# A change to a kernel

A Trainium2 kernel in Tile. Each change is traced through the code before it is run; then its result is given, and at the end why.

## The inputs

From the reference program:

~~~python
kernel_name = 'mk_adj_resnorm_d2_adj_64_36567a'
def setup_inputs(seed: int = 0):
    np.random.seed(seed)
    _w = jnp.asarray
    def _rec_inputs():
        import jax
        import jax.numpy as jnp
        _gk = jax.random.key(seed)
        x = -0.0002928 + 1 * jax.random.normal(jax.random.fold_in(_gk, 1), (8, 2048, 64), jnp.float32)
        _w = (1.0 + jnp.arange(2048, dtype=jnp.float32)) ** -0.5
        _w = _w / _w.mean()
        _pij = jnp.clip(0.00390625 * _w[:, None] * _w[None, :], 0.0, 1.0)
        _a = jax.random.uniform(jax.random.fold_in(_gk, 2), (2048, 2048)) < _pij
        _a = jnp.logical_or(_a, jnp.swapaxes(_a, -1, -2))
        _a = jnp.logical_or(_a, jnp.eye(2048, dtype=bool))
        _af = _a.astype(jnp.float32)
        _af = _af / jnp.maximum(_af.sum(-1, keepdims=True), 1.0)
        adj = _af
        return x, adj
    x, adj = _rec_inputs()
    def _L0_gnn_setup():
        import jax, jax.numpy as jnp
        import numpy as np
        key = jax.random.key(seed)
        ks = jax.random.split(key, 5)
        B, N, IN, OUT, K, D = (32, 2048, 64, 64, 3, 16)
        x = jax.random.normal(ks[0], (B, N, IN), dtype=jnp.float32)
        A = jax.random.uniform(ks[1], (N, N), dtype=jnp.float32)
        A = A / jnp.sum(A, axis=-1, keepdims=True)
        embedding = jax.random.normal(ks[2], (N, D), dtype=jnp.float32) * 0.3
        weight = jax.random.normal(ks[3], (D, K, IN, OUT), dtype=jnp.float32) * 0.1
        bias = jax.random.normal(ks[4], (D, OUT), dtype=jnp.float32) * 0.1
        return {'x': x, 'A': A, 'embedding': embedding, 'weight': weight, 'bias': bias}
    _L0_gnn_all = _L0_gnn_setup()
    _L0_gnn_in = {k: v for k, v in _L0_gnn_all.items() if k in ('embedding', 'weight', 'bias', )}
    del _L0_gnn_all
    def _L1_gnn_setup():
        import jax, jax.numpy as jnp
        import numpy as np
        CHEB_K = 3
        EMBED_DIM = 16
        DIM_IN = 64
        DIM_OUT = 64
        key = jax.random.key(seed)
        k1, k2, k3, k4, k5 = jax.random.split(key, 5)
        B, N, C, D = (32, 2048, DIM_IN, EMBED_DIM)
        x = jax.random.normal(k1, (B, N, C), dtype=jnp.float32)
        node_embeddings = jax.random.normal(k2, (N, D), dtype=jnp.float32)
        lap = jax.random.normal(k3, (N, N), dtype=jnp.float32) / jnp.sqrt(jnp.float32(N))
        weights_pool = jax.random.normal(k4, (D, CHEB_K + 1, C, DIM_OUT), dtype=jnp.float32) * 0.05
        bias_pool = jax.random.normal(k5, (D, DIM_OUT), dtype=jnp.float32) * 0.05
        return {'x': x, 'node_embeddings': node_embeddings, 'lap': lap, 'weights_pool': weights_pool, 'bias_pool': bias_pool}
    _L1_gnn_all = _L1_gnn_setup()
    _L1_gnn_in = {k: v for k, v in _L1_gnn_all.items() if k in ('node_embeddings', 'weights_pool', 'bias_pool', )}
    del _L1_gnn_all
    return {
        "x": x,
        "adj": adj,
        "L0_gnn_embedding": _L0_gnn_in["embedding"],
        "L0_gnn_weight": _L0_gnn_in["weight"],
        "L0_gnn_bias": _L0_gnn_in["bias"],
        "L1_gnn_node_embeddings": _L1_gnn_in["node_embeddings"],
        "L1_gnn_weights_pool": _L1_gnn_in["weights_pool"],
        "L1_gnn_bias_pool": _L1_gnn_in["bias_pool"],
    }
~~~

## The kernel

This version passes the check below.

~~~python
from contextlib import ExitStack
import concourse.bass as bass
import concourse.tile as tile
from concourse import mybir
from concourse.masks import make_identity
from concourse._compat import with_exitstack
F32 = mybir.dt.float32
F32R = mybir.dt.float32r
AF = mybir.ActivationFunctionType
ALU = mybir.AluOpType
AX = mybir.AxisListType
P = 128
N = 2048
B = 8
C = 64
D = 16
NJ = N // P
BC = B * C
NB = 256
NBLK = N // NB
SB = NB // P
BQ = BC // P
GROUPS = NB * B // P
LN_EPS = 1e-5
V0 = C // 2
V1 = C // 4
class Pinned:
    def __init__(self, tc, engine):
        self._tc, self._engine = tc, engine
    def __getattr__(self, name):
        f = getattr(self._engine, name)
        def call(*args, **kwargs):
            return self._tc.keep_in_program_order(f(*args, **kwargs))
        return call
@with_exitstack
def two_graph_layers(ctx: ExitStack, tc: tile.TileContext, x, x_t, adj_b, layers, out):
    nc = tc.nc
    PSUM = bass.MemoryType.PSUM
    pe, dve, act, pool = (Pinned(tc, e) for e in (nc.tensor, nc.vector, nc.scalar, nc.gpsimd))
    sp = Pinned(tc, nc.sync)
    const = ctx.enter_context(tc.tile_pool(name="const", bufs=1))
    feat = ctx.enter_context(tc.tile_pool(name="feat", bufs=1))
    stream = ctx.enter_context(tc.tile_pool(name="stream", bufs=4))
    wgt = ctx.enter_context(tc.tile_pool(name="wgt", bufs=1))
    two = ctx.enter_context(tc.tile_pool(name="two", bufs=2))
    one = ctx.enter_context(tc.tile_pool(name="one", bufs=1))
    four = ctx.enter_context(tc.tile_pool(name="four", bufs=4))
    small = ctx.enter_context(tc.tile_pool(name="small", bufs=2))
    dram = ctx.enter_context(tc.tile_pool(name="dram", bufs=1, space=bass.MemoryType.DRAM))
    ps_acc = ctx.enter_context(tc.tile_pool(name="ps_acc", bufs=2, space=PSUM))
    ps_big = ctx.enter_context(tc.tile_pool(name="ps_big", bufs=2, space=PSUM))
    def heads(t):
        return t.rearrange("p (b c) -> p b c", b=B)
    def big(name):
        return ps_big.tile([P, 2, 512], F32, tag="big", name=name)
    def copy(i, dst, src, scale=None):
        if i % 2:
            act.activation(dst, src, AF.Copy, scale=scale or 1.0)
        elif scale:
            dve.tensor_scalar(dst, src, scale, None, op0=ALU.mult)
        else:
            dve.tensor_copy(dst, src)
    X = [None] * NJ
    U = [None] * NJ
    def new_x(j):
        X[j] = feat.tile([P, BC], F32, tag=f"x{j}", name=f"x{j}")
        return X[j]
    for j in range(NJ):
        act.dma_start(out=new_x(j), in_=x[j * P:(j + 1) * P, :])
    def halves(a, h, lo):
        dve.tensor_copy(h, a)
        dve.tensor_tensor(lo, a, h.bitcast(F32), op=ALU.subtract)
        return h.bitcast(F32), lo.bitcast(F32)
    raw = []
    for li, (emb_t, _, _, bias) in enumerate(layers):
        e = two.tile([P, NB], F32, tag="acc", name="eraw")
        pool.dma_start(out=e, in_=emb_t.rearrange("d (c n) -> (d c) n", c=NBLK))
        b = four.tile([D, C], F32, tag="f2k", name="braw")
        pool.dma_start(out=b, in_=bias)
        raw.append((e, b))
    ident = const.tile([P, P], F32, tag="ident", name="ident")
    make_identity(nc, ident)
    eps = const.tile([P, 1], F32, tag="eps", name="eps")
    nc.vector.memset(eps, LN_EPS)
    mask = const.tile([P, 4], F32, tag="mask", name="mask")
    e01 = [const.tile([P, 2, NB], F32R, tag=f"e01{i}", name=f"e01{i}") for i in range(2)]
    es = [const.tile([P, NB], F32R, tag=f"es{i}", name=f"es{i}") for i in range(2)]
    bst = [const.tile([P, C], F32R, tag=f"bst{i}", name=f"bst{i}") for i in range(2)]
    s1 = const.tile([P, N], F32R, tag="s1", name="s1")
    for t in (*e01, *bst, *es, s1):
        nc.gpsimd.memset(t.bitcast(F32), 0.0)
    cst = const.tile([P, NJ], F32, tag="cst", name="cst")
    inv = const.tile([P, NJ], F32, tag="inv", name="inv")
    estk = []
    for li, (e, b) in enumerate(raw):
        hl = one.tile([P, 2, NB], F32R, tag="sq", name="hl")
        eh = halves(e, hl[:, 0, :], hl[:, 1, :])
        hb = four.tile([D, 2, C], F32R, tag="f2k", name="hb")
        bh = halves(b, hb[:, 0, :], hb[:, 1, :])
        ed = dram.tile([4 * D, N], F32, tag=f"ed{li}", name=f"ed{li}")
        for q in range(4):
            pool.dma_start(out=ed[q * D:(q + 1) * D, :].rearrange("d (c n) -> (d c) n", c=NBLK), in_=eh[q % 2])
            pool.dma_start(out=bst[li][q * D:(q + 1) * D, :].bitcast(F32), in_=bh[q // 2])
        if li == 1:
            for q in range(4):
                pool.dma_start(out=s1[q * D:(q + 1) * D, :].bitcast(F32),
                               in_=ed[(q // 2) * D:(q // 2 + 1) * D, :])
        estk.append(ed)
    dve.tensor_reduce(mask, ident.rearrange("p (q n b) -> p n q b", q=4, n=4), AX.XY, ALU.add)
    wd = {k: [dram.tile([P, 8, P], F32, tag=f"wd{k}{c}", name=f"wd{k[0]}{k[1]}{c}") for c in range(v // 8)]
          for k, v in {(0, 0): V0, (0, 1): V1, (1, 0): V0, (1, 1): V0}.items()}
    raw_weights = {}
    def load_weights(li, kk, c):
        part = slice(8 * c, 8 * c + 8)
        a = one.tile([P, 8, P], F32, tag="wraw", name="wraw")
        act.dma_start(out=a, in_=layers[li][1][kk][:, part, :])
        third = None
        if kk == 0:
            third = one.tile([P, 8, C], F32, tag="wthird", name="wthird")
            act.dma_start(out=third, in_=layers[li][2][:, part, :])
        raw_weights[li, kk, c] = a, third
    def split_weights(li, kk, c):
        a, third = raw_weights.pop((li, kk, c))
        if kk == 0:
            dve.tensor_tensor(a[:, :, 0:C], a[:, :, 0:C], third, op=ALU.subtract)
        s = one.tile([P, 8, P], F32R, tag="wsplit", name="wsplit")
        dve.tensor_copy(s, a)
        for r in (32, 96):
            dve.tensor_tensor(s[r:r + 32, :, :], a[r:r + 32, :, :], s[r:r + 32, :, :].bitcast(F32),
                              op=ALU.subtract)
        pool.dma_start(out=wd[li, kk][c], in_=s.bitcast(F32))
    bxd = {(li, j): dram.tile([NB * B, C], F32, tag=f"bx{li}{j}", name=f"bx{li}{j}")
           for li in range(2) for j in range(NBLK)}
    pd = {(li, j): dram.tile([P, GROUPS * C], F32, tag=f"pd{li}{j}", name=f"pd{li}{j}")
          for li in range(2) for j in range(NBLK)}
    x1d = [dram.tile([NB * B, C], F32, tag=f"x1d{j}", name=f"x1d{j}") for j in range(NBLK)]
    cd = [dram.tile([2, SB, P], F32, tag=f"cd{j}", name=f"cd{j}") for j in range(NBLK)]
    def rows_of(t):
        return t.rearrange("(s p) o -> p s o", p=P)
    class Stage:
        def __init__(self, n, li, kk, j):
            self.n, self.li, self.kk, self.j = n, li, kk, j
            self.half = (li, kk) == (0, 1)
            self.units = C // 2 if self.half else C
            self.e01 = e01[n % 2]
            self.t = None
        def load_e(self):
            queue = pool if self.n == 0 else sp
            cols = slice(self.j * NB, (self.j + 1) * NB)
            for h in range(2):
                queue.dma_start(out=self.e01[64 * h:64 * h + 64, h, :].bitcast(F32), in_=estk[self.li][:, cols])
            if self.half:
                sp.dma_start(out=es[self.j % 2][0:4 * D, :].bitcast(F32), in_=estk[1][:, cols])
            if (self.li, self.kk) == (1, 1):
                self.c = two.tile([P, 2, NB], F32, tag="c", name="c")
                sp.dma_start(out=self.c, in_=cd[self.j].rearrange("k s p -> k (s p)").partition_broadcast(P))
        def load_acc(self):
            self.acc = two.tile([P, GROUPS, C], F32, tag="acc", name="acc")
            if self.kk == 0:
                pool.dma_start(out=self.acc, in_=rows_of(bxd[self.li, self.j]))
            else:
                sp.dma_start(out=self.acc, in_=pd[self.li, self.j].rearrange("p (s o) -> p s o", o=C))
        def features(self):
            if self.t is None:
                self.t = two.tile([P, NB, B], F32, tag="t", name="t")
            return self.t
        def load_xt(self):
            t = self.features()
            sp.dma_start(out=t[0:C, :, :], in_=x_t[:, self.j * NB:(self.j + 1) * NB, :])
        def bias(self):
            ps = big("pb")
            for s in range(SB):
                pe.matmul(ps[:, s, 0:C], self.e01[:, 0, s * P:(s + 1) * P], bst[self.li], start=True, stop=True)
            for s in range(SB):
                j = SB * self.j + s
                bx = four.tile([P, BC], F32, tag="f2k", name="bx")
                dve.tensor_tensor(heads(bx), heads(X[j]), ps[:, s, None, 0:C].to_broadcast([P, B, C]), op=ALU.add)
                rows = bxd[self.li, self.j].rearrange("(n b) o -> n b o", b=B)[s * P:(s + 1) * P]
                pool.dma_start(out=rows, in_=heads(bx))
        def weights(self, g):
            if g % 4 == 0:
                self.ws = two.tile([P, 8, P], F32R, tag="wst", name="wst")
                sp.dma_start(out=self.ws.bitcast(F32), in_=wd[self.li, self.kk][g // 4])
            if g == 0:
                room = wgt.tile([P, NB * C], F32, tag="w", name="w")
                self.room = room[:, NB * self.units:]
                self.w = room[:, 0:NB * self.units].rearrange("p (n o) -> p n o", n=NB)
            ps = big("pw")
            psv = ps.rearrange("p a (u n) -> p (a u) n", n=NB)
            for i in range(4):
                pe.matmul(psv[:, i, :], self.ws[:, 2 * (g % 4) + i // 2, :], self.e01[:, i % 2, :],
                          start=True, stop=True)
            copy(g if not self.half else 1, self.w[:, :, 4 * g:4 * g + 4], psv.rearrange("p u n -> p n u"))
        def apply(self, c):
            ps = big("po")
            s0 = 4 * c
            t = self.t.rearrange("p n b -> p (n b)")
            for s in range(4):
                for q in range(4):
                    n0 = (s0 + s) * 16 + 4 * q
                    rows, nodes = slice(n0 * B, n0 * B + 32), slice(n0, n0 + 4)
                    if self.half:
                        for h in range(2):
                            r = slice(64 * h, 64 * h + 64)
                            pe.matmul(ps[32 * q:32 * q + 32, h, s * P:(s + 1) * P], t[r, rows],
                                      self.w[r, nodes, :].rearrange("p n o -> p (n o)"), start=True, stop=True)
                    else:
                        psv = ps.rearrange("p a (s x) -> p (a s) x", s=2)
                        pe.matmul(psv[32 * q:32 * q + 32, s, :], t[:, rows],
                                  self.w[:, nodes, :].rearrange("p n o -> p (n o)"), start=True, stop=True)
            acc = self.acc[:, s0:s0 + 4, :]
            for i in range(4):
                if self.half:
                    for h in range(2):
                        dst = acc[:, :, 32 * h:32 * h + 32]
                        src = ps[:, h, :].rearrange("p (s n o) -> p s n o", s=4, n=4)[:, :, i, :]
                        dve.scalar_tensor_tensor(dst, src, mask[:, i:i + 1], dst, op0=ALU.mult, op1=ALU.add)
                else:
                    src = ps.rearrange("p a (s n o) -> p (a s) n o", s=2, n=4)[:, :, i, :]
                    dve.scalar_tensor_tensor(acc, src, mask[:, i:i + 1], acc, op0=ALU.mult, op1=ALU.add)
        def post(self, part, s0=0, s1=GROUPS):
            a = self.acc[:, s0:s1, :]
            flat = a.rearrange("p s o -> p (s o)")
            g = s1 - s0
            if self.kk == 0:
                if part == 0:
                    pool.dma_start(out=pd[self.li, self.j], in_=flat)
                return
            if part == 0:
                mean = small.tile([P, GROUPS], F32, tag="mean", name="mean")[:, 0:g]
                dve.tensor_reduce(mean, a, AX.X, ALU.add)
                dve.tensor_scalar(mean, mean, 1.0 / C, None, op0=ALU.mult)
                dve.tensor_tensor(a, a, mean[:, :, None].to_broadcast([P, g, C]), op=ALU.subtract)
                self.sq = one.tile([P, GROUPS, C], F32, tag="sq", name="sq")[:, 0:g, :]
                act.activation(self.sq.rearrange("p s o -> p (s o)"), flat, AF.Square)
            elif part == 1:
                dev = small.tile([P, GROUPS], F32, tag="dev", name="dev")[:, 0:g]
                dve.tensor_reduce(dev, self.sq, AX.X, ALU.add)
                act.activation(dev, dev, AF.Sqrt, bias=eps, scale=1.0 / C)
                self.dev = dev
            else:
                rstd = small.tile([P, GROUPS], F32, tag="rstd", name="rstd")[:, 0:g]
                dve.reciprocal(rstd, self.dev)
                dve.tensor_tensor(a, a, rstd[:, :, None].to_broadcast([P, g, C]), op=ALU.mult)
                if self.li == 1:
                    rows = slice(self.j * NB * B + s0 * P, self.j * NB * B + s1 * P)
                    sp.dma_start(out=rows_of(out[rows, :]), in_=a)
                    return
                pool.dma_start(out=rows_of(x1d[self.j]), in_=a)
                nodes = x1d[self.j].rearrange("(n b) o -> n (b o)", b=B)
                for s in range(SB):
                    pool.dma_start(out=new_x(SB * self.j + s), in_=nodes[s * P:(s + 1) * P, :])
        def turn(self, k, slabs):
            ps = big("pt")
            psv = ps.rearrange("p a (q n) -> p (a q) n", n=P)
            for s in range(SB):
                for q in range(BQ):
                    pe.transpose(psv[:, s * BQ + q, :], slabs[SB * self.j + s][:, q * P:(q + 1) * P], ident)
            t = self.features()
            for s in range(SB):
                for par in range(2):
                    src = psv[64 * par:64 * par + 64, s * BQ:(s + 1) * BQ, :]
                    copy(s, t[64 * k:64 * k + 64, s * P:(s + 1) * P, par::2], src.rearrange("p q n -> p n q"))
        def graph(self):
            if self.kk == 0:
                return [(self.product_u(), self.end_u)]
            v = (self.turned(U, self.adjacency()), self.end_v)
            return [v] if self.li == 0 else [v, (self.turned(X, self.softmax()), self.end_z)]
        def adjacency(self):
            a = None
            for m in range(NJ):
                if m % 4 == 0:
                    a = stream.tile([P, 4, NB], F32, tag="a", name="a")
                    sp.dma_start(out=a, in_=adj_b[self.j][:, m:m + 4, :])
                yield a[:, m % 4, :]
        def softmax(self):
            for m in range(NJ):
                yield self.p[m // 2][:, m % 2, :]
        def product_u(self):
            self.acc_u = ps_acc.tile([P, SB, BC], F32, tag="acc", name="pu")
            for m, a in enumerate(self.adjacency()):
                for s in range(SB):
                    pe.matmul(self.acc_u[:, s, :], a[:, s * P:(s + 1) * P], X[m],
                              start=(m == 0), stop=(m == NJ - 1))
                    yield 2
        def end_u(self):
            for s in range(SB):
                j = SB * self.j + s
                U[j] = feat.tile([P, BC], F32, tag=f"u{j}", name=f"u{j}")
                copy(s, U[j], self.acc_u[:, s, :])
        def turned(self, stationary, moving):
            self.acc_t = ps_acc.tile([P, BQ, NB], F32, tag="acc", name="pv")
            for m, a in enumerate(moving):
                for q in range(BQ):
                    pe.matmul(self.acc_t[:, q, :], stationary[m][:, q * P:(q + 1) * P], a,
                              start=(m == 0 and q % 2 == 0), stop=(m == NJ - 1 and q % 2 == 1))
                    yield 1
        def end_v(self):
            t = self.features()
            for h in range(2 if self.half else 1):
                for par in range(2):
                    src = self.acc_t[64 * par:64 * par + 64, :, :].rearrange("p q n -> p n q")
                    copy(1 - h, t[64 * h:64 * h + 64, :, par::2], src, 2.0)
        def end_z(self):
            t = self.features()
            for par in range(2):
                r = slice(64 * par, 64 * par + 64)
                dve.tensor_tensor(t[64:128, :, par::2], self.acc_t[r, :, :].rearrange("p q n -> p n q"),
                                  self.c[r, 1, :, None].to_broadcast([64, NB, BQ]), op=ALU.mult)
        def scores(self, c):
            ps = big("ps")
            for i in range(2):
                m = 2 * c + i
                pe.matmul(ps[:, 0, i * NB:(i + 1) * NB], s1[:, m * P:(m + 1) * P], self.e01[:, 0, :],
                          start=True, stop=True)
            p = four.tile([P, 2, NB], F32, tag="f2k", name="p")
            dve.scalar_tensor_tensor(p, ps[:, 0, :].rearrange("p (m n) -> p m n", m=2), 0.0,
                                     self.c[:, 0, None, :].to_broadcast([P, 2, NB]),
                                     op0=ALU.max, op1=ALU.subtract)
            act.activation(p.rearrange("p m n -> p (m n)"), p.rearrange("p m n -> p (m n)"), AF.Exp)
            self.p[c] = p
        def scores_of_rows(self, s, h):
            ps = big("pr")
            for i in range(2):
                at = (2 * h + i) * 512
                pe.matmul(ps[:, i, :], es[self.j % 2][:, s * P:(s + 1) * P], s1[:, at:at + 512],
                          start=True, stop=True)
            dve.tensor_scalar(self.room[:, s * N + h * 1024:s * N + (h + 1) * 1024],
                              ps.rearrange("p a x -> p (a x)"), 0.0, None, op0=ALU.max)
        def statistics(self, s):
            j = SB * self.j + s
            r = self.room[:, s * N:(s + 1) * N]
            dve.tensor_reduce(cst[:, j:j + 1], r, AX.X, ALU.max)
            low = small.tile([P, 1], F32, tag="low", name="low")
            dve.tensor_scalar(low, cst[:, j:j + 1], -1.0, None, op0=ALU.mult)
            total = small.tile([P, 1], F32, tag="total", name="total")
            act.activation(r, r, AF.Exp, bias=low, accum_out=total)
            dve.reciprocal(inv[:, j:j + 1], total)
        def store_c(self):
            for k, a in enumerate((cst, inv)):
                pool.dma_start(out=cd[self.j][k].rearrange("s p -> p s"),
                               in_=a[:, SB * self.j:SB * self.j + SB])
    later = [(0, 1, c) for c in range(V1 // 8)] + [(1, k, c) for k in range(2) for c in range(V0 // 8)]
    stages = [Stage(n, n // 16, n // 8 % 2, n % 8) for n in range(32)]
    stages[0].load_e()
    for c in range(V0 // 8):
        load_weights(0, 0, c)
        split_weights(0, 0, c)
    plans = [{} for _ in stages]
    def put(n, i, f, *args):
        plans[n].setdefault(i, []).append((f, args))
    def spread(n, first, last, jobs):
        for i, job in enumerate(jobs):
            put(n, first + (last - first) * i // max(len(jobs) - 1, 1), *job)
    for n, st in enumerate(stages):
        late = n < 24
        weights = [(st.weights, g) for g in range(st.units // 4)]
        if st.half:
            spread(n + 1, 2, 18, weights)
        elif late:
            spread(n + 1, 2, 36, weights)
        else:
            spread(n, 50 if n == 24 else 24, 124, weights)
        if n + 1 < len(stages):
            if st.kk == 0:
                put(n + 1, 4, st.turn, 1, U)
            at = 20 if st.half else 38 if late else 12
            for c in range(4):
                put(n + 1, at + c + (8 * (c // 2) if st.half else 0), st.apply, c)
            for k in range(3):
                put(n + 1, at + (14 if st.half else 6) + 4 * k, st.post, k)
            put(n, 54 if 8 < n < 16 else 44 if n < 25 else 30, stages[n + 1].load_e)
        if st.kk == 0:
            put(*((n, 30) if n else (1, 1)), st.bias)
            if st.li == 0:
                put(n, 20, st.load_xt)
            else:
                put(n, 50, st.turn, 0, X)
        put(*((n, 48) if n else (1, 26)), st.load_acc)
        if st.half:
            for s in range(SB):
                for h in range(2):
                    put(n + 1, 36 + 12 * s + 4 * h, st.scores_of_rows, s, h)
                put(n + 1, 44 + 12 * s, st.statistics, s)
            put(n + 1, 62, st.store_c)
        if (st.li, st.kk) == (1, 1):
            st.p = [None] * 8
            for c in range(8):
                put(n, 40 + 8 * c, st.scores, c)
        if n < len(later):
            put(*((n, 10) if n else (n, 50)), load_weights, *later[n])
            put(n + 1, 0, split_weights, *later[n])
    for n, st in enumerate(stages):
        done = 0
        todo = sorted(plans[n])
        def catch_up():
            while todo and todo[0] <= done:
                for f, args in plans[n][todo.pop(0)]:
                    f(*args)
        for product, end in st.graph():
            for k in product:
                done += k
                catch_up()
            end()
        done = 1000
        catch_up()
    for c in range(4):
        stages[-1].apply(c)
        for k in range(3):
            stages[-1].post(k, 4 * c, 4 * c + 4)
def kernel(x, adj, L0_gnn_embedding, L0_gnn_weight, L0_gnn_bias,
           L1_gnn_node_embeddings, L1_gnn_weights_pool, L1_gnn_bias_pool):
    import numpy as np
    import concourse.bacc as bacc
    from concourse.bass_utils import run_bass_kernel_spmd
    def laid(a, shape, order, flat):
        return np.ascontiguousarray(np.asarray(a).reshape(shape).transpose(order)).reshape(flat)
    def four_times(a):
        return np.ascontiguousarray(np.repeat(a[:, None], 4, axis=1)).reshape(P, *a.shape[2:])
    arrays = {
        "x": laid(x, (B, N, C), (1, 0, 2), (N, BC)),
        "x_t": laid(x, (B, N, C), (2, 1, 0), (C, N, B)),
        "adj_b": laid(adj, (NBLK, NB, NJ, P), (0, 3, 2, 1), (NBLK, P, NJ, NB)),
    }
    for li, (emb, weight, bias) in enumerate((
            (L0_gnn_embedding, L0_gnn_weight, L0_gnn_bias),
            (L1_gnn_node_embeddings, L1_gnn_weights_pool, L1_gnn_bias_pool))):
        weight = np.asarray(weight)
        arrays[f"embt{li}"] = laid(emb, (N, D), (1, 0), (D, N))
        arrays[f"bias{li}"] = laid(bias, (D, C), (0, 1), (D, C))
        arrays[f"w{li}0"] = four_times(laid(weight[:, 0:2], (D, 2, C, V0, 2), (4, 0, 3, 1, 2), (2, D, V0, P)))
        arrays[f"w{li}2"] = four_times(laid(weight[:, 2], (D, C, V0, 2), (3, 0, 2, 1), (2, D, V0, C)))
        if li:
            arrays["w11"] = four_times(laid(weight[:, 2:4], (D, 2, C, V0, 2), (4, 0, 3, 1, 2), (2, D, V0, P)))
        else:
            arrays["w01"] = four_times(laid(weight[:, 2], (D, C, 2, V1, 2), (4, 0, 3, 2, 1), (2, D, V1, P)))
    nc = bacc.Bacc("TRN2", target_bir_lowering=False, num_devices=1, dynamic_dma_scratch_size=4096)
    ap = {name: nc.dram_tensor(f"in_{name}", a.shape, mybir.dt.from_np(a.dtype), kind="ExternalInput").ap()
          for name, a in arrays.items()}
    out = nc.dram_tensor("out", (N * B, C), F32, kind="ExternalOutput").ap()
    layers = [(ap[f"embt{li}"], (ap[f"w{li}0"], ap[f"w{li}1"]), ap[f"w{li}2"], ap[f"bias{li}"])
              for li in range(2)]
    with tile.TileContext(nc) as tc:
        two_graph_layers(tc, ap["x"], ap["x_t"], ap["adj_b"], layers, out)
    r = run_bass_kernel_spmd(nc, [{f"in_{name}": a for name, a in arrays.items()}], core_ids=[0])
    return laid(r.results[0]["out"], (N, B, C), (1, 0, 2), (B, N, C))
~~~

## The check

Each version is built for the chip and then run in the instruction-level simulator with its race detector on. The run must end, and the outputs must be finite and agree with the reference within bounds. A version can fail by a data race, a semaphore race, a deadlock, NaN or inf, wrong values, a read of memory that it has not written, or a refusal by the build. The simulator fills memory that was never written with NaN and refuses most reads of bytes that still belong to an earlier tile. Tile gives a tile its slot at its first write; tiles of one tag take their slots in the order in which the code first writes them, while other ready work may be reordered; a deadlock over slots is found when the kernel is built. The race detector takes semaphore waits and drains, with what follows from them, as order. Queue order serves between TensorE's matmuls and transposes, except in the row-tile case below; on another engine it does not order a compute instruction's write after an earlier compute instruction's read, whatever the distance. It also counts as data races, when nothing orders them, two engines on one PSUM bank and 32-partition quadrant, reads included; two matmuls from different row tiles of one tiling mode into one bank and quadrant; and two Pool instructions in which different Q7 cores both read or both write the same 16 partitions, the cores being counted from each operand's start partition. A wait on an engine's compute instruction covers its earlier compute instructions. Most reads of SBUF or PSUM bytes last written under another tensor's name are refused, padding included.

## Change 1, to the kernel above

~~~diff
--- before.py
+++ after.py
@@ -110,20 +110,20 @@
     wd = {k: [dram.tile([P, 8, P], F32, tag=f"wd{k}{c}", name=f"wd{k[0]}{k[1]}{c}") for c in range(v // 8)]
           for k, v in {(0, 0): V0, (0, 1): V1, (1, 0): V0, (1, 1): V0}.items()}
     raw_weights = {}
-    def load_weights(li, kk, c):
+    def load_weights(li, kk, c, room=None):
         part = slice(8 * c, 8 * c + 8)
-        a = one.tile([P, 8, P], F32, tag="wraw", name="wraw")
+        a = room[0] if room else one.tile([P, 8, P], F32, tag="wraw", name="wraw")
         act.dma_start(out=a, in_=layers[li][1][kk][:, part, :])
         third = None
         if kk == 0:
-            third = one.tile([P, 8, C], F32, tag="wthird", name="wthird")
+            third = room[1] if room else one.tile([P, 8, C], F32, tag="wthird", name="wthird")
             act.dma_start(out=third, in_=layers[li][2][:, part, :])
         raw_weights[li, kk, c] = a, third
-    def split_weights(li, kk, c):
+    def split_weights(li, kk, c, room=None):
         a, third = raw_weights.pop((li, kk, c))
         if kk == 0:
             dve.tensor_tensor(a[:, :, 0:C], a[:, :, 0:C], third, op=ALU.subtract)
-        s = one.tile([P, 8, P], F32R, tag="wsplit", name="wsplit")
+        s = room.bitcast(F32R) if room else one.tile([P, 8, P], F32R, tag="wsplit", name="wsplit")
         dve.tensor_copy(s, a)
         for r in (32, 96):
             dve.tensor_tensor(s[r:r + 32, :, :], a[r:r + 32, :, :], s[r:r + 32, :, :].bitcast(F32),
@@ -137,6 +137,23 @@
     cd = [dram.tile([2, SB, P], F32, tag=f"cd{j}", name=f"cd{j}") for j in range(NBLK)]
     def rows_of(t):
         return t.rearrange("(s p) o -> p s o", p=P)
+    class Ahead:
+        def __init__(self, bufs, new, load, order):
+            self.bufs, self.new, self.load = bufs, new, load
+            self.order, self.ready = list(order), []
+        def next(self):
+            while len(self.ready) < self.bufs and self.order:
+                t = self.new()
+                self.load(t, self.order.pop(0))
+                self.ready.append(t)
+            return self.ready.pop(0)
+    adj = Ahead(4, lambda: stream.tile([P, 4, NB], F32, tag="a", name="a"),
+                lambda t, jm: sp.dma_start(out=t, in_=adj_b[jm[0]][:, jm[1]:jm[1] + 4, :]),
+                [(j, m) for _ in range(4) for j in range(NBLK) for m in range(0, NJ, 4)])
+    wst = Ahead(2, lambda: two.tile([P, 8, P], F32R, tag="wst", name="wst"),
+                lambda t, c: sp.dma_start(out=t.bitcast(F32), in_=c),
+                [wd[k][c] for k in ((0, 0), (0, 1), (1, 0), (1, 1)) for _ in range(NBLK)
+                 for c in range((V1 if k == (0, 1) else V0) // 8)])
     class Stage:
         def __init__(self, n, li, kk, j):
             self.n, self.li, self.kk, self.j = n, li, kk, j
@@ -145,15 +162,14 @@
             self.e01 = e01[n % 2]
             self.t = None
         def load_e(self):
-            queue = pool if self.n == 0 else sp
             cols = slice(self.j * NB, (self.j + 1) * NB)
             for h in range(2):
-                queue.dma_start(out=self.e01[64 * h:64 * h + 64, h, :].bitcast(F32), in_=estk[self.li][:, cols])
+                pool.dma_start(out=self.e01[64 * h:64 * h + 64, h, :].bitcast(F32), in_=estk[self.li][:, cols])
             if self.half:
-                sp.dma_start(out=es[self.j % 2][0:4 * D, :].bitcast(F32), in_=estk[1][:, cols])
+                pool.dma_start(out=es[self.j % 2][0:4 * D, :].bitcast(F32), in_=estk[1][:, cols])
             if (self.li, self.kk) == (1, 1):
                 self.c = two.tile([P, 2, NB], F32, tag="c", name="c")
-                sp.dma_start(out=self.c, in_=cd[self.j].rearrange("k s p -> k (s p)").partition_broadcast(P))
+                pool.dma_start(out=self.c, in_=cd[self.j].rearrange("k s p -> k (s p)").partition_broadcast(P))
         def load_acc(self):
             self.acc = two.tile([P, GROUPS, C], F32, tag="acc", name="acc")
             if self.kk == 0:
@@ -179,8 +195,7 @@
                 pool.dma_start(out=rows, in_=heads(bx))
         def weights(self, g):
             if g % 4 == 0:
-                self.ws = two.tile([P, 8, P], F32R, tag="wst", name="wst")
-                sp.dma_start(out=self.ws.bitcast(F32), in_=wd[self.li, self.kk][g // 4])
+                self.ws = wst.next()
             if g == 0:
                 room = wgt.tile([P, NB * C], F32, tag="w", name="w")
                 self.room = room[:, NB * self.units:]
@@ -190,7 +205,7 @@
             for i in range(4):
                 pe.matmul(psv[:, i, :], self.ws[:, 2 * (g % 4) + i // 2, :], self.e01[:, i % 2, :],
                           start=True, stop=True)
-            copy(g if not self.half else 1, self.w[:, :, 4 * g:4 * g + 4], psv.rearrange("p u n -> p n u"))
+            copy(g, self.w[:, :, 4 * g:4 * g + 4], psv.rearrange("p u n -> p n u"))
         def apply(self, c):
             ps = big("po")
             s0 = 4 * c
@@ -231,11 +246,12 @@
                 dve.tensor_reduce(mean, a, AX.X, ALU.add)
                 dve.tensor_scalar(mean, mean, 1.0 / C, None, op0=ALU.mult)
                 dve.tensor_tensor(a, a, mean[:, :, None].to_broadcast([P, g, C]), op=ALU.subtract)
-                self.sq = one.tile([P, GROUPS, C], F32, tag="sq", name="sq")[:, 0:g, :]
-                act.activation(self.sq.rearrange("p s o -> p (s o)"), flat, AF.Square)
+                if s0 == 0:
+                    self.sq = one.tile([P, GROUPS, C], F32, tag="sq", name="sq")
+                act.activation(self.sq[:, s0:s1, :].rearrange("p s o -> p (s o)"), flat, AF.Square)
             elif part == 1:
                 dev = small.tile([P, GROUPS], F32, tag="dev", name="dev")[:, 0:g]
-                dve.tensor_reduce(dev, self.sq, AX.X, ALU.add)
+                dve.tensor_reduce(dev, self.sq[:, s0:s1, :], AX.X, ALU.add)
                 act.activation(dev, dev, AF.Sqrt, bias=eps, scale=1.0 / C)
                 self.dev = dev
             else:
@@ -244,7 +260,7 @@
                 dve.tensor_tensor(a, a, rstd[:, :, None].to_broadcast([P, g, C]), op=ALU.mult)
                 if self.li == 1:
                     rows = slice(self.j * NB * B + s0 * P, self.j * NB * B + s1 * P)
-                    sp.dma_start(out=rows_of(out[rows, :]), in_=a)
+                    (pool if s1 - s0 == GROUPS else sp).dma_start(out=rows_of(out[rows, :]), in_=a)
                     return
                 pool.dma_start(out=rows_of(x1d[self.j]), in_=a)
                 nodes = x1d[self.j].rearrange("(n b) o -> n (b o)", b=B)
@@ -270,8 +286,7 @@
             a = None
             for m in range(NJ):
                 if m % 4 == 0:
-                    a = stream.tile([P, 4, NB], F32, tag="a", name="a")
-                    sp.dma_start(out=a, in_=adj_b[self.j][:, m:m + 4, :])
+                    a = adj.next()
                 yield a[:, m % 4, :]
         def softmax(self):
             for m in range(NJ):
@@ -303,10 +318,12 @@
                     copy(1 - h, t[64 * h:64 * h + 64, :, par::2], src, 2.0)
         def end_z(self):
             t = self.features()
-            for par in range(2):
-                r = slice(64 * par, 64 * par + 64)
-                dve.tensor_tensor(t[64:128, :, par::2], self.acc_t[r, :, :].rearrange("p q n -> p n q"),
-                                  self.c[r, 1, :, None].to_broadcast([64, NB, BQ]), op=ALU.mult)
+            for half in range(SB):
+                n = slice(half * P, half * P + P)
+                for par in range(2):
+                    r = slice(64 * par, 64 * par + 64)
+                    dve.tensor_tensor(t[64:128, n, par::2], self.acc_t[r, :, n].rearrange("p q n -> p n q"),
+                                      self.c[r, 1, n, None].to_broadcast([64, P, BQ]), op=ALU.mult)
         def scores(self, c):
             ps = big("ps")
             for i in range(2):
@@ -343,9 +360,11 @@
     later = [(0, 1, c) for c in range(V1 // 8)] + [(1, k, c) for k in range(2) for c in range(V0 // 8)]
     stages = [Stage(n, n // 16, n // 8 % 2, n % 8) for n in range(32)]
     stages[0].load_e()
+    room = wgt.tile([P, NB * C], F32, tag="w", name="w")[:, 0:V0 // 8 * 2560].rearrange("p (c v x) -> p c v x", v=8, x=320)
     for c in range(V0 // 8):
-        load_weights(0, 0, c)
-        split_weights(0, 0, c)
+        load_weights(0, 0, c, (room[:, c, :, 0:P], room[:, c, :, 2 * P:2 * P + C]))
+    for c in range(V0 // 8):
+        split_weights(0, 0, c, room[:, c, :, P:2 * P])
     plans = [{} for _ in stages]
     def put(n, i, f, *args):
         plans[n].setdefault(i, []).append((f, args))
@@ -355,41 +374,44 @@
     for n, st in enumerate(stages):
         late = n < 24
         weights = [(st.weights, g) for g in range(st.units // 4)]
-        if st.half:
+        if n == 15:
+            spread(n, 44, 62, weights)
+        elif st.half:
             spread(n + 1, 2, 18, weights)
         elif late:
-            spread(n + 1, 2, 36, weights)
+            spread(n + 1, 1, 34, weights)
         else:
-            spread(n, 50 if n == 24 else 24, 124, weights)
+            spread(n, 52 if n == 24 else 28, 124, weights)
         if n + 1 < len(stages):
             if st.kk == 0:
-                put(n + 1, 4, st.turn, 1, U)
-            at = 20 if st.half else 38 if late else 12
+                put(n + 1, 37, st.turn, 1, U)
+            at, gap, posts = (6, 11, 26) if n == 15 else (20, 11, 42) if st.half else (42, 9, 56) if late else (10, 9, 24)
             for c in range(4):
-                put(n + 1, at + c + (8 * (c // 2) if st.half else 0), st.apply, c)
+                put(n + 1, at + gap * (c // 2), st.apply, c)
             for k in range(3):
-                put(n + 1, at + (14 if st.half else 6) + 4 * k, st.post, k)
+                put(n + 1, posts + (3 if late else 4) * k, st.post, k)
             put(n, 54 if 8 < n < 16 else 44 if n < 25 else 30, stages[n + 1].load_e)
         if st.kk == 0:
-            put(*((n, 30) if n else (1, 1)), st.bias)
+            put(*((n, 28) if n else (1, 0)), st.bias)
             if st.li == 0:
                 put(n, 20, st.load_xt)
             else:
-                put(n, 50, st.turn, 0, X)
+                put(n, 47, st.turn, 0, X)
         put(*((n, 48) if n else (1, 26)), st.load_acc)
         if st.half:
+            first = 20 if n == 14 else 36
             for s in range(SB):
                 for h in range(2):
-                    put(n + 1, 36 + 12 * s + 4 * h, st.scores_of_rows, s, h)
-                put(n + 1, 44 + 12 * s, st.statistics, s)
+                    put(n + 1, first + 6 * s + 3 * h, st.scores_of_rows, s, h)
+                put(n + 1, first + 6 + 6 * s, st.statistics, s)
             put(n + 1, 62, st.store_c)
         if (st.li, st.kk) == (1, 1):
             st.p = [None] * 8
             for c in range(8):
                 put(n, 40 + 8 * c, st.scores, c)
         if n < len(later):
-            put(*((n, 10) if n else (n, 50)), load_weights, *later[n])
-            put(n + 1, 0, split_weights, *later[n])
+            put(*((n, 10) if n else (1, 20)), load_weights, *later[n])
+            put(*((n + 1, 0) if n else (1, 60)), split_weights, *later[n])
     for n, st in enumerate(stages):
         done = 0
         todo = sorted(plans[n])
@@ -404,10 +426,13 @@
             end()
         done = 1000
         catch_up()
-    for c in range(4):
-        stages[-1].apply(c)
+    last = stages[-1]
+    for i in range(4 + 3):
+        if i < 4:
+            last.apply(i)
         for k in range(3):
-            stages[-1].post(k, 4 * c, 4 * c + 4)
+            if 0 <= i - 1 - k < 4:
+                last.post(k, 4 * (i - 1 - k), 4 * (i - k))
 def kernel(x, adj, L0_gnn_embedding, L0_gnn_weight, L0_gnn_bias,
            L1_gnn_node_embeddings, L1_gnn_weights_pool, L1_gnn_bias_pool):
     import numpy as np
~~~

### Trace

1. The diff, hunk by hunk.
- `load_weights` and `split_weights` take an optional `room`, otherwise tags `wraw`, `wthird`, `wsplit` (pool `one`, bufs=1).
- `Ahead` adds prefetch for `a` (4 slots) and `wst` (2 slots), loaded on sp.
- `load_e` moves its DMAs from sp to pool.
- `weights` uses `wst.next()`; the copy engine now alternates for the half stages too.
- `post` keeps one `sq` tile per stage and slices it; layer 1's full output DMA moves to pool.
- `adjacency` uses `adj.next()`.
- `end_z` is split over two 128-node halves.
- Setup: the `w` slot serves as staging, four loads then four splits.
- Plans: new indices for weights, turn, apply, post, bias, scores, and for `load_weights`/`split_weights` of `later[0]`.
- Tail: `apply` and `post` of the last stage are skewed.

2. Setup staging. `V0 // 8 * 2560` is 4 × 2560 = 10240 columns of the 16384 in tag `w`, and `v=8, x=320` gives 8 × 320 = 2560 per chunk. Columns 0:128 hold `a`, 128:256 the split, 256:320 the third. The ranges are disjoint and are all written before they are read: the DMAs fill `a` and `third`, and `tensor_copy(s, a)` fills `s` before the subtraction. The bitcast keeps 4-byte elements. Stage 0's `weights(0)` first writes the next `w` tile in plan 1, after every staging accessor has been issued. This closes.

3. Does `wst` read a DRAM chunk before it is written? After call k, k+1 tiles have been loaded. The first call reads `wd[0,0][0]` and `[1]`, both written in setup. Call 32 (stage 7, g=12, in plan 8) loads `wd[0,1][0]`, whose split is placed at (1,60). The order list holds 4 chunks for each of 8 stages, then 2 (V1//8), then 4 and 4. `self.units // 4` is 16 or 8 values of g, so 4 or 2 calls per stage, which matches. The last `later` entry, n=9, is split at (10,0), long before layer 1 needs it.

4. Can the `wst` or `a` prefetch want a slot whose readers are issued later? At call 2 of `wst` the new tile is the third and takes the first tile's slot. That tile's matmuls, g=0..3, have already been issued. For `a`, the call at m=4 loads the fifth tile, and the generator resumes only after the m=3 matmuls have been issued. A middle trip and a stage boundary behave alike, and 4 × 8 × 4 = 128 loads match 32 stages × 4 calls. These waits point backwards only.

5. Which puts land in plan 1 for the later weights? The lines are
`put(*((n, 10) if n else (1, 20)), load_weights, *later[n])`
`put(*((n + 1, 0) if n else (1, 60)), split_weights, *later[n])`.
For n=0, `later[0]` = (0,1,0) is loaded at (1,20) and split at (1,60). For n=1, `later[1]` = (0,1,1) is loaded at (1,10) and split at (2,0). For n=2 the load is at (2,10) and the split at (3,0).

6. Run plan 1 in sorted order. Stage 1 has kk=0, and `product_u` yields 2 for each of 32 matmuls, so `done` reaches 64 and indices 10, 20 and 60 are met in that order.
- At 10: `load_weights(0,1,1)` creates `wraw` tile A, with an act DMA into it.
- At 20: `load_weights(0,1,0)` creates `wraw` tile B, with an act DMA into it.
- At 60: `split_weights(0,1,0)`, where DVE reads B.
- Stage 2, index 0: `split_weights(0,1,1)`, where DVE reads A.

7. Can A and B live together? Both come from `one.tile([P, 8, P], F32, tag="wraw", ...)` with `room` None, and pool `one` has `bufs=1`. B's first write is its DMA, which needs A's slot. A is freed only after its last reader, the DVE copy and subtractions of `split_weights(0,1,1)`. The dictionary `raw_weights` keeps the two apart by key, but adds no slot.

8. Could DVE run the split of A early? `dve` is `Pinned`, and every call goes through `keep_in_program_order`. The split of B precedes the split of A in that order. The cycle is: DMA into B waits for release of A; release of A waits for DVE split of A; that follows DVE split of B; that waits for DMA into B. The act side closes a second loop: `act` is pinned too, so copies after index 20, such as the odd-g `copy` in `weights`, stand behind B's DMA, and the matmuls and DVE work that follow depend on them.

9. Does the earlier plan show the contrast? There `later[0]` was loaded at (0,50) and split at (1,0), before `later[1]` was loaded at (1,10). One slot sufficed, with A-type and B-type lifetimes disjoint. The new indices overlap them.

10. Remaining places, briefly. In stage 15, stage 14's `apply` runs at 20 and 31, its score rows at 20 to 29 and its statistics at 26 and 32. Stage 15's own `weights(0)` starts at 44, so the `w` slot is free by then. Stage 15's e01 was loaded in stage 14.

11. `end_z` covers nodes 0:128 and 128:256 with the scale `[64, P, BQ]`, which matches the `[64, 128, 4]` source and destination. In the tail, i runs 0..6 and `post(k)` is for c = i-1-k, so each part follows its `apply`. `self.dev` is overwritten only after use: at a given i, k=1 of chunk i-2 runs before k=2 of chunk i-3. That second call therefore reads the `self.dev` of chunk i-2 rather than its own.

12. Following that order: at i=3, k=1 sets `self.dev` for chunk 1, then k=2 takes `self.dev` for chunk 0. The overwrite mentioned in step 11 is thus not after use; the "only after use" claim is wrong. Chunk 0 would be scaled by chunk 1's deviation, chunk 1 by chunk 2's and chunk 2 by chunk 3's; chunk 3 gets its own. That would give finite wrong values in the last 256-node block, if the program ever ran.

13. Ranking. The `wraw` cycle of steps 6 to 8 holds on every schedule, because the slot count and both pinned orders are fixed, and it is met while the kernel is being built. The `self.dev` fault needs a finished run and so comes second. The forecast is a deadlock over the single `wraw` slot, between the loads at (1,10) and (1,20).

Verdict before the run: it deadlocks (chance of passing: 2 in 100).

### Result

The version deadlocked.

~~~text
DeadlockException: Deadlock detected!
Tile wraw_429 (needed by I-430, InstDMACopy from kernel.py::33) is waiting for a slot of tag 'wraw' (without tag= or offset=, a tile's tag is its name) of pool 'one' (bufs=1); all of that tag's slots are held by wraw_388.
Tile pw_476 (needed by I-477, InstMatmult from kernel.py::33) is waiting for a slot of tag 'big' of pool 'ps_big' (bufs=2); all of that tag's slots are held by pw_442, pw_469.
Tile a_557 (needed by I-558, InstDMACopy from kernel.py::33) is waiting for a slot of tag 'a' (without tag= or offset=, a tile's tag is its name) of pool 'stream' (bufs=4); all of that tag's slots are held by a_320, a_335, a_411, a_482.
If the tiles on a line above must be live at the same time, raise bufs= for their tag or give some of them another tag.
  line 468, in kernel: with tile.TileContext(nc) as tc:
~~~

## Trying a fix

Steps 5 to 8 found it: `wraw_388` is tile A, and `wraw_429` is tile B, whose DMA I-430 needs the one slot of `one`. The `pw_476` and `a_557` lines are likely followers. Step 12's `self.dev` slip is mended too, by running the later part first.

~~~diff
--- before.py
+++ after.py
@@ -411,6 +411,6 @@
                 put(n, 40 + 8 * c, st.scores, c)
         if n < len(later):
-            put(*((n, 10) if n else (1, 20)), load_weights, *later[n])
-            put(*((n + 1, 0) if n else (1, 60)), split_weights, *later[n])
+            put(n, 10 if n else 50, load_weights, *later[n])
+            put(n + 1, 0, split_weights, *later[n])
     for n, st in enumerate(stages):
         done = 0
@@ -431,5 +431,5 @@
         if i < 4:
             last.apply(i)
-        for k in range(3):
+        for k in reversed(range(3)):
             if 0 <= i - 1 - k < 4:
                 last.post(k, 4 * (i - 1 - k), 4 * (i - k))
~~~

The first later chunk is loaded at (0,50) and split at (1,0), before the load at (1,10), so one `wraw` slot serves without a cycle. In the tail, part 2 of a chunk reads `self.dev` before part 1 of the next replaces it. No tile or byte is added. The prefetch and the moved plans have not yet run; their waits, recounted, point backwards, which leaves a modest risk of a race. Chance of passing: 84 in 100.

The patched version passed the check.

The run confirms that the cycle is gone and that the values agree; the patched version was not run on a chip. The patch cures the fault, and gives up only the later place of the first load and split. The load could also follow the split of `later[1]` at (2,0), if its own split is moved too and comes before the load at (2,10); no run shows that. The two hunks ran together, so the pass proves neither alone; the `self.dev` hunk rests on step 12.

## Why change 1 failed

With `bufs=1`, a tile's last reader must not wait, through the pinned orders or its data, for the next tile's first write. Here the split of A stands behind the split of B on `dve`, and the split of B needs B's DMA. The slot count and the pinned orders come from the code, and the held slot from the message. Before the change, `later[0]` was split at (1, 0), ahead of the next load, and each tail chunk ran its three parts before the next chunk began.

On a chip. The build stops while the instructions are being ordered, so no program exists and nothing reaches a chip.

The trace in hindsight. The forecast was right. Steps 6 to 8 decided it, by listing the indices 10, 20 and 60 against one slot and the pinned `dve` order.

Step 11 is false where it says "`self.dev` is overwritten only after use". At i=3, k=1 writes it for chunk 1 before k=2 reads it for chunk 0. Step 12 corrects this.

The resulting fault was not run in the failing version, which the build refused first. The patched version lacks it, because `for k in reversed(range(3)):` reads `self.dev` before replacing it. No run shows that fault by itself.

To carry over. When load and split calls are moved between plan indices, list them in sorted order for each tag. With n slots, check that no tile's last reader waits, through the pinned orders or its data, for the first write of the tile n places later, unless another of that tag's slots can come free before that write.
